# First full version of the macaron block (routed FFN, windowed attention, routed FFN) in raw Bass with hand-written semaphores

A Trainium2 kernel in raw Bass, reviewed for correctness before it was run.

## The reference

~~~python
import numpy as np
import jax
import jax.numpy as jnp
def _softmax(x, axis=-1):
    return jax.nn.softmax(x, axis=axis)
def _gelu(x):
    return jax.nn.gelu(x, approximate=True)
def _silu(x):
    return jax.nn.silu(x)
def _sigmoid(x):
    return jax.nn.sigmoid(x)
def _layernorm(x, axis=-1, eps=1e-05):
    m = jnp.mean(x, axis=axis, keepdims=True)
    v = jnp.var(x, axis=axis, keepdims=True)
    return (x - m) / jnp.sqrt(v + eps)
def _scatter_add(tgt, idx, src, axis=0):
    return tgt.at[idx].add(src)
def _segment_sum(src, seg, n):
    return jax.ops.segment_sum(src, seg, n)
kernel_name = 'mk_macaron_d1_jaxref_r4_77af8a'
def setup_inputs(seed: int=0):
    np.random.seed(seed)
    _w = jnp.asarray
    def _L0_attn_setup():
        import jax, jax.numpy as jnp
        import numpy as np
        import math
        B, S, HID = (2, 1000, 256)
        H, W, STRIDE = (16, 128, 64)
        D = HID // H
        key = jax.random.key(seed)
        ks = jax.random.split(key, 10)
        std = 0.02
        inp = {'hidden_states': jax.random.normal(ks[0], (B, S, HID), dtype=jnp.float32), 'Wq': jax.random.normal(ks[1], (HID, HID), dtype=jnp.float32) * std, 'bq': jnp.zeros((HID,), dtype=jnp.float32), 'Wk': jax.random.normal(ks[2], (HID, HID), dtype=jnp.float32) * std, 'bk': jnp.zeros((HID,), dtype=jnp.float32), 'Wv': jax.random.normal(ks[3], (HID, HID), dtype=jnp.float32) * std, 'bv': jnp.zeros((HID,), dtype=jnp.float32), 'Wo': jax.random.normal(ks[4], (HID, HID), dtype=jnp.float32) * std, 'bo': jnp.zeros((HID,), dtype=jnp.float32), 'pos_bias': jax.random.normal(ks[5], (H, W, W), dtype=jnp.float32) * std}
        return inp
    _L0_attn_in = _L0_attn_setup()
    def _L0_ffn_setup():
        import jax, jax.numpy as jnp
        import numpy as np
        D_MODEL = 256
        FFN_DIM = 512
        NUM_EXPERTS = 8
        NUM_GROUPS = 4
        EXPERTS_PER_GROUP = NUM_EXPERTS // NUM_GROUPS
        TOP_K = 2
        GROUPS_TOP_K = 1
        EPS = 1e-09
        def _topk_normalized(scores, k):
            vals, idx = jax.lax.top_k(scores, k)
            vals = vals / (jnp.sum(vals, axis=-1, keepdims=True) + EPS)
            return (vals, idx)
        key = jax.random.key(seed)
        ks = jax.random.split(key, 6)
        B, S = (2, 256)
        x = jax.random.normal(ks[0], (B, S, D_MODEL), dtype=jnp.float32)
        sd = 0.02
        macro_w = jax.random.normal(ks[1], (D_MODEL, NUM_GROUPS), dtype=jnp.float32) * sd
        micro_w = jax.random.normal(ks[2], (NUM_GROUPS, D_MODEL, EXPERTS_PER_GROUP), dtype=jnp.float32) * sd
        gate_w = jax.random.normal(ks[3], (NUM_EXPERTS, D_MODEL, FFN_DIM), dtype=jnp.float32) * sd
        up_w = jax.random.normal(ks[4], (NUM_EXPERTS, D_MODEL, FFN_DIM), dtype=jnp.float32) * sd
        down_w = jax.random.normal(ks[5], (NUM_EXPERTS, FFN_DIM, D_MODEL), dtype=jnp.float32) * sd
        return {'x': x, 'macro_w': macro_w, 'micro_w': micro_w, 'gate_w': gate_w, 'up_w': up_w, 'down_w': down_w}
    _L0_ffn_in = _L0_ffn_setup()
    _d = {'L0_attn_hidden_states': _L0_attn_in['hidden_states'], 'L0_attn_Wq': _L0_attn_in['Wq'], 'L0_attn_bq': _L0_attn_in['bq'], 'L0_attn_Wk': _L0_attn_in['Wk'], 'L0_attn_bk': _L0_attn_in['bk'], 'L0_attn_Wv': _L0_attn_in['Wv'], 'L0_attn_bv': _L0_attn_in['bv'], 'L0_attn_Wo': _L0_attn_in['Wo'], 'L0_attn_bo': _L0_attn_in['bo'], 'L0_attn_pos_bias': _L0_attn_in['pos_bias'], 'L0_ffn_macro_w': _L0_ffn_in['macro_w'], 'L0_ffn_micro_w': _L0_ffn_in['micro_w'], 'L0_ffn_gate_w': _L0_ffn_in['gate_w'], 'L0_ffn_up_w': _L0_ffn_in['up_w'], 'L0_ffn_down_w': _L0_ffn_in['down_w']}
    _x0 = _d['L0_attn_hidden_states']
    _d['L0_attn_hidden_states'] = jax.random.normal(jax.random.fold_in(jax.random.key(seed), 1), (8, 512, 256), dtype=_x0.dtype)
    del _x0
    return _d
def reference(L0_attn_hidden_states, L0_attn_Wq, L0_attn_bq, L0_attn_Wk, L0_attn_bk, L0_attn_Wv, L0_attn_bv, L0_attn_Wo, L0_attn_bo, L0_attn_pos_bias, L0_ffn_macro_w, L0_ffn_micro_w, L0_ffn_gate_w, L0_ffn_up_w, L0_ffn_down_w):
    def _L0_attn_ref(hidden_states, Wq, bq, Wk, bk, Wv, bv, Wo, bo, pos_bias):
        import jax, jax.numpy as jnp
        import numpy as np
        import math
        B, S, HID = (2, 1000, 256)
        H, W, STRIDE = (16, 128, 64)
        D = HID // H
        Bb, Ss, Hid = hidden_states.shape
        scale = 1.0 / math.sqrt(D)
        def split_heads(x):
            return x.reshape(Bb, Ss, H, D).transpose(0, 2, 1, 3)
        q = split_heads(hidden_states @ Wq + bq)
        k = split_heads(hidden_states @ Wk + bk)
        v = split_heads(hidden_states @ Wv + bv)
        n_win = (Ss - W) // STRIDE + 1
        starts = jnp.arange(n_win) * STRIDE
        idx = starts[:, None] + jnp.arange(W)
        qw = q[:, :, idx]
        kw = k[:, :, idx]
        vw = v[:, :, idx]
        scores = jnp.einsum('bhnqd,bhnkd->bhnqk', qw, kw) * scale + pos_bias[None, :, None]
        probs = jax.nn.softmax(scores, axis=-1)
        ow = jnp.einsum('bhnqk,bhnkd->bhnqd', probs, vw)
        flat = idx.reshape(-1)
        merged = jnp.zeros((Bb, H, Ss, D), dtype=ow.dtype).at[:, :, flat].add(ow.reshape(Bb, H, -1, D))
        counts = jnp.zeros((Ss,), dtype=jnp.float32).at[flat].add(1.0)
        ls = Ss - W
        qt, kt, vt = (q[:, :, ls:], k[:, :, ls:], v[:, :, ls:])
        st = jnp.einsum('bhqd,bhkd->bhqk', qt, kt) * scale + pos_bias[None]
        ot = jnp.einsum('bhqk,bhkd->bhqd', jax.nn.softmax(st, axis=-1), vt)
        merged = merged.at[:, :, ls:].add(ot)
        counts = counts.at[ls:].add(1.0)
        merged = merged / jnp.clip(counts, 1.0, None)[None, None, :, None]
        ctx = merged.transpose(0, 2, 1, 3).reshape(Bb, Ss, Hid)
        return ctx @ Wo + bo
    def _L0_ffn_ref(x, macro_w, micro_w, gate_w, up_w, down_w):
        import jax, jax.numpy as jnp
        import numpy as np
        D_MODEL = 256
        FFN_DIM = 512
        NUM_EXPERTS = 8
        NUM_GROUPS = 4
        EXPERTS_PER_GROUP = NUM_EXPERTS // NUM_GROUPS
        TOP_K = 2
        GROUPS_TOP_K = 1
        EPS = 1e-09
        def _topk_normalized(scores, k):
            vals, idx = jax.lax.top_k(scores, k)
            vals = vals / (jnp.sum(vals, axis=-1, keepdims=True) + EPS)
            return (vals, idx)
        B, S, D = x.shape
        T = B * S
        xf = x.reshape(T, D)
        macro_scores = jax.nn.sigmoid(xf @ macro_w)
        mv, mi = _topk_normalized(macro_scores, GROUPS_TOP_K)
        macro_full = jnp.sum(jax.nn.one_hot(mi, NUM_GROUPS, dtype=xf.dtype) * mv[..., None], axis=1)
        micro_scores = jax.nn.sigmoid(jnp.einsum('td,gde->tge', xf, micro_w))
        uv, ui = _topk_normalized(micro_scores, TOP_K)
        micro_full = jnp.sum(jax.nn.one_hot(ui, EXPERTS_PER_GROUP, dtype=xf.dtype) * uv[..., None], axis=2)
        w = (macro_full[:, :, None] * micro_full).reshape(T, NUM_EXPERTS)
        gate = jax.nn.silu(jnp.einsum('td,edf->tef', xf, gate_w))
        up = jnp.einsum('td,edf->tef', xf, up_w)
        h = gate * up
        out = jnp.einsum('te,tef,efd->td', w, h, down_w)
        return out.reshape(B, S, D)
    x = L0_attn_hidden_states
    x = x + 0.5 * _L0_ffn_ref(_layernorm(x, axis=-1), L0_ffn_macro_w, L0_ffn_micro_w, L0_ffn_gate_w, L0_ffn_up_w, L0_ffn_down_w)
    x = x + _L0_attn_ref(_layernorm(x, axis=-1), L0_attn_Wq, L0_attn_bq, L0_attn_Wk, L0_attn_bk, L0_attn_Wv, L0_attn_bv, L0_attn_Wo, L0_attn_bo, L0_attn_pos_bias)
    x = x + 0.5 * _L0_ffn_ref(_layernorm(x, axis=-1), L0_ffn_macro_w, L0_ffn_micro_w, L0_ffn_gate_w, L0_ffn_up_w, L0_ffn_down_w)
    return x
_drawn_inputs = setup_inputs
def setup_inputs(seed=0):
    import zlib
    import numpy as np
    out = dict(_drawn_inputs(seed))
    spreads = {'L0_attn_bq': (0.0, 0.8),
     'L0_attn_bk': (0.0, 0.8),
     'L0_attn_bv': (0.0, 0.1),
     'L0_attn_bo': (0.0, 0.1)}
    factors = {'L0_attn_Wq': 8.0,
     'L0_attn_Wk': 8.0,
     'L0_attn_Wv': 6.928,
     'L0_attn_pos_bias': 8.0,
     'L0_ffn_macro_w': 3.918,
     'L0_ffn_micro_w': 8.0,
     'L0_ffn_gate_w': 3.431,
     'L0_ffn_up_w': 3.39,
     'L0_ffn_down_w': 3.387}
    for name, (base, spread) in spreads.items():
        noise = np.random.default_rng([zlib.crc32(name.encode()), seed]).standard_normal(out[name].shape)
        drawn = base * np.exp(spread * noise) if base else spread * noise
        out[name] = jnp.asarray(drawn.astype(out[name].dtype))
    for name, factor in factors.items():
        out[name] = (out[name] * factor).astype(out[name].dtype)
    return out
~~~

## The kernel

A first version; none has passed the check yet.

The kernel keeps the residual of all 4096 tokens in SBUF and runs three layer-normed stages over it. Each FFN stage sorts tokens by their top group through an indirect scatter, runs only that group's two experts on up to 35 tiles in a software pipeline over all engines, and gathers the results back. The attention stage reuses the expert-weight memory, computes overlapping 128-token windows four heads at a time against a zero-padded key layout, and accumulates windows on GpSimd. Explicit semaphores order every hand-over, including steps on the Vector engine that depend on one another.

~~~python
import concourse.bass as bass
from concourse import mybir
from contextlib import ExitStack
F32 = mybir.dt.float32
I32 = mybir.dt.int32
ALU = mybir.AluOpType
ACT = mybir.ActivationFunctionType
AX = mybir.AxisListType
P = 128
B, S, D = 8, 512, 256
T = B * S
NT = T // P
TB = S // P
DC = D // P
F = 512
FC = F // P
G, E = 4, 2
NEXP = G * E
NS = NT + G - 1
NR = G + NEXP
RW = D + E
H, HD = 16, 16
W, STRIDE = 128, 64
NWIN = (S - W) // STRIDE + 1
HQ = 4
NQ = H // HQ
UNITS = NWIN * NQ
HS = 32
HC = P // HD
LN_EPS = 1e-5
TOPK_EPS = 1e-9
BIG = 3.0e38
def macaron_kernel(nc, x_in, Wq, bq, Wk, bk, Wv, bv, Wo, bo, pos_bias, macro_w, micro_w, gate_w, up_w, down_w, out):
    ctx = ExitStack()
    with ctx:
        def sb(name, shape, dt=F32):
            return ctx.enter_context(nc.sbuf_tensor(name, shape, dt))
        def sem(name):
            return ctx.enter_context(nc.semaphore(name))
        sorted_rows = nc.dram_tensor("sorted_rows", [NS * P, RW], F32, kind="Internal").ap()
        sorted_out = nc.dram_tensor("sorted_out", [NS * P, D], F32, kind="Internal").ap()
        res = sb("res", [P, NT, D])
        wgu = sb("wgu", [P, 2 * DC * NEXP * F])
        wd = sb("wd", [P, FC, NEXP, D])
        wg = wgu[:, 0:DC * NEXP * F].rearrange("p (c e f) -> p c e f", c=DC, e=NEXP)
        wu = wgu[:, DC * NEXP * F:].rearrange("p (c e f) -> p c e f", c=DC, e=NEXP)
        big = sb("big", [P, NS * RW])
        rows = big[:, :].rearrange("p (t r) -> p t r", r=RW)
        ident = sb("ident", [P, P])
        tri = sb("tri", [P, P])
        ones = sb("ones", [P, P])
        wr = sb("wr", [P, DC, NR])
        stats = sb("stats", [P, NT, 6])
        mean = sb("mean", [P, NT])
        rstd = sb("rstd", [P, NT])
        ln_t = sb("ln_t", [P, 4, NT])
        xn2 = sb("xn2", [P, 2, D])
        xs = sb("xs", [P, RW])[:]
        wts = sb("wts", [P, NS, E])
        rt = sb("rt", [P, 2, DC, P])
        sg = sb("sg", [P, NT, NR])
        oh = sb("oh", [P, G, NT])
        rsc = sb("rsc", [P, 8, NT])
        cnt = sb("cnt", [P, G, NT])
        pre = sb("pre", [P, G, NT])
        gsc = sb("gsc", [P, 4, G])
        gint = sb("gint", [P, 2, G], I32)
        posf = sb("posf", [P, NT])
        pos = sb("pos", [P, NT], I32)
        tile_no = sb("tile_no", [P, NS])
        tgrp_f = sb("tgrp_f", [P, 2, NS])
        tile_group = sb("tile_group", [P, NS], I32)
        xt = sb("xt", [P, DC, P])
        sl = sb("sl", [P, E, F])
        hb = sb("hb", [P, E, F])
        ht = sb("ht", [P, E, F])
        at = [0]
        def part(*shape):
            n = 1
            for k in shape:
                n *= k
            v = wgu[:, at[0]:at[0] + n]
            at[0] += n
            names = "abcd"[:len(shape)]
            if len(shape) > 1:
                v = v.rearrange(f"p ({' '.join(names)}) -> p {' '.join(names)}",
                                **{c: k for c, k in zip(names, shape)})
            return v
        nbias = part(H, W)
        wq_s, wk_s, wv_s = part(DC, D), part(DC, D), part(DC, D)
        wo_s = part(NQ, D)
        bv_s = part(D)
        xa = part(TB, D)
        xnt = part(DC, S)
        qt = part(DC, S)
        kt = part(DC, S)
        va = part(NWIN, H, HS)
        sbuf_s = part(2, HQ, W)
        prob = part(2, HQ, W)
        pt_s = part(2, HQ * W)
        nmax = part(2, HQ)
        rcp = sb("rcp", [P, NQ, W])[:]
        ct = sb("ct", [P, 2, NQ, W])
        ctxt = sb("ctxt", [P, NQ, S])
        inv_count = sb("inv_count", [P, S])[:]
        qkb = part(4, DC)
        km = big[:, 0:H * S].rearrange("p (h s) -> p h s", h=H)
        bank = [ctx.enter_context(nc.psum_tensor(f"bank{i}", [P, 512], F32)) for i in range(8)]
        const_made = sem("const_made")
        zero_made = sem("zero_made")
        rows_zeroed = sem("rows_zeroed")
        x_loaded = sem("x_loaded")
        wr_loaded = sem("wr_loaded")
        w_loaded = sem("w_loaded")
        stats_done = sem("stats_done")
        dve_step = sem("dve_step")
        act_step = sem("act_step")
        var_ready = sem("var_ready")
        std_ready = sem("std_ready")
        xn_ready = sem("xn_ready")
        rt_psum = sem("rt_psum")
        rt_ready = sem("rt_ready")
        logits_done = sem("logits_done")
        sig_ready = sem("sig_ready")
        onehot_ready = sem("onehot_ready")
        rank_done = sem("rank_done")
        pos_ready = sem("pos_ready")
        scattered = sem("scattered")
        xs_loaded = sem("xs_loaded")
        xt_psum = sem("xt_psum")
        xt_ready = sem("xt_ready")
        gu_done = sem("gu_done")
        silu_done = sem("silu_done")
        h_ready = sem("h_ready")
        ht_psum = sem("ht_psum")
        ht0_ready = sem("ht0_ready")
        ht1_ready = sem("ht1_ready")
        d_done = sem("d_done")
        y_ready = sem("y_ready")
        y_stored = sem("y_stored")
        w_taken = sem("w_taken")
        x2_ready = sem("x2_ready")
        y_gathered = sem("y_gathered")
        res_ready = sem("res_ready")
        out_stored = sem("out_stored")
        aw_loaded = sem("aw_loaded")
        pads_made = sem("pads_made")
        acon_ready = sem("acon_ready")
        xa_ready = sem("xa_ready")
        xnt_psum = sem("xnt_psum")
        xnt0_ready = sem("xnt0_ready")
        xnt1_ready = sem("xnt1_ready")
        proj_done = sem("proj_done")
        q_ready = sem("q_ready")
        k_ready = sem("k_ready")
        v_ready = sem("v_ready")
        km_loaded = sem("km_loaded")
        s_done = sem("s_done")
        sb_ready = sem("sb_ready")
        p_ready = sem("p_ready")
        pt_psum = sem("pt_psum")
        pt_ready = sem("pt_ready")
        pv_done = sem("pv_done")
        rcp_ready = sem("rcp_ready")
        ct_ready = sem("ct_ready")
        acc_zero = sem("acc_zero")
        acc_done = sem("acc_done")
        ctx_ready = sem("ctx_ready")
        o_done = sem("o_done")
        res_attn = sem("res_attn")
        step = {"dve": 0}
        block = ctx.enter_context(nc.Block())
        @block.sync
        def _(sp):
            for b in range(B):
                sp.dma_start(res[:, b * TB:(b + 1) * TB, :],
                             x_in[b].rearrange("(t p) d -> p t d", p=P)).then_inc(x_loaded, 16)
            sp.dma_start(wr[:, :, 0:G], macro_w.rearrange("(c p) g -> p c g", p=P)).then_inc(wr_loaded, 16)
            for g in range(G):
                sp.dma_start(wr[:, :, G + E * g:G + E * g + E],
                             micro_w[g].rearrange("(c p) e -> p c e", p=P)).then_inc(wr_loaded, 16)
            sp.wait_ge(zero_made, 1)
            sp.dma_start(sorted_rows.rearrange("(t p) r -> p t r", p=P), rows).then_inc(rows_zeroed, 16)
            def load_gate_up():
                for e in range(NEXP):
                    sp.dma_start(wg[:, :, e, :], gate_w[e].rearrange("(c p) f -> p c f", p=P)).then_inc(w_loaded, 16)
                    sp.dma_start(wu[:, :, e, :], up_w[e].rearrange("(c p) f -> p c f", p=P)).then_inc(w_loaded, 16)
            load_gate_up()
            for e in range(NEXP):
                sp.dma_start(wd[:, :, e, :], down_w[e].rearrange("(c p) n -> p c n", p=P)).then_inc(w_loaded, 16)
            def ffn(n):
                t0 = n * NS
                sp.wait_ge(scattered, 16 * NT * (n + 1))
                with sp.Fori(0, NS) as j:
                    sp.wait_ge(xt_psum, j + t0)
                    sp.wait_ge(w_taken, j + t0)
                    sp.dma_start(xs, sorted_rows[bass.ds(j * P, P), :]).then_inc(xs_loaded, 16)
            ffn(0)
            sp.wait_ge(y_ready, NS)
            sp.wait_ge(pads_made, 3)
            sp.dma_start(nbias, pos_bias.rearrange("h q k -> q h k")).then_inc(aw_loaded, 16)
            sp.dma_start(wq_s, Wq.rearrange("(c p) n -> p c n", p=P)).then_inc(aw_loaded, 16)
            sp.dma_start(wk_s, Wk.rearrange("(c p) n -> p c n", p=P)).then_inc(aw_loaded, 16)
            sp.dma_start(wv_s, Wv.rearrange("(c p) n -> p c n", p=P)).then_inc(aw_loaded, 16)
            sp.dma_start(bv_s, bv.partition_broadcast(P)).then_inc(aw_loaded, 16)
            sp.dma_start(qkb[:, 0, :], bq.rearrange("(c p) -> p c", p=P), allow_slow_non_contiguous=True).then_inc(aw_loaded, 16)
            sp.dma_start(qkb[:, 1, :], bk.rearrange("(c p) -> p c", p=P), allow_slow_non_contiguous=True).then_inc(aw_loaded, 16)
            for j in range(HQ):
                sp.dma_start(wo_s[HS * j:HS * j + HD, :, :],
                             Wo.rearrange("(q j i) n -> j i q n", q=NQ, j=HQ)[j]).then_inc(aw_loaded, 16)
            sp.dma_start(wo_s[HD:HD + 1, 0, :], bo.rearrange("(a n) -> a n", a=1)).then_inc(aw_loaded, 16)
            with sp.Fori(0, B) as b:
                sp.wait_ge(k_ready, b * DC + DC)
                sp.wait_ge(s_done, b * UNITS)
                for h in range(H):
                    r = HD * (h % HC)
                    sp.dma_start(km[r:r + HD, h, :], kt[r:r + HD, h // HC, :]).then_inc(km_loaded, 16)
            sp.wait_ge(res_attn, B * TB)
            load_gate_up()
            ffn(1)
            with sp.Fori(0, NT) as t:
                sp.wait_ge(res_ready, t + (NT + 1))
                sp.dma_start(out[bass.ds(t * P, P), :], res[:, bass.ds(t, 1), :]).then_inc(out_stored, 16)
            sp.wait_ge(out_stored, 16 * NT)
        @block.gpsimd
        def _(pool):
            pool.memset(big[:], 0.0).then_inc(zero_made, 1)
            pool.memset(ident[:], 0.0).then_inc(const_made, 1)
            pool.memset(tri[:], 1.0).then_inc(const_made, 1)
            pool.memset(ones[:], 1.0).then_inc(const_made, 1)
            pool.iota(tile_no[:], pattern=[[1, NS]], base=0, channel_multiplier=0,
                      allow_small_or_imprecise_dtypes=True).then_inc(const_made, 1)
            pool.wait_ge(const_made, 4)
            pool.affine_select(out=ident[:], in_=ident[:], compare_op=ALU.not_equal, fill=1.0, base=0,
                               pattern=[[-1, P]], channel_multiplier=1).then_inc(const_made, 1)
            pool.affine_select(out=tri[:], in_=tri[:], compare_op=ALU.is_gt, fill=0.0, base=0,
                               pattern=[[1, P]], channel_multiplier=-1).then_inc(const_made, 1)
            def scatter(n):
                pool.wait_ge(pos_ready, n + 1)
                if n == 0:
                    pool.wait_ge(rows_zeroed, 16)
                for t in range(NT):
                    pool.indirect_dma_start(sorted_rows, bass.IndirectOffsetOnAxis(ap=pos[:, t:t + 1], axis=0),
                                            rows[:, t, :], None).then_inc(scattered, 16)
            def ffn(n):
                t0 = n * NS
                def take_weights(j):
                    pool.wait_ge(xs_loaded, (j + (t0 + 1)) * 16)
                    at_ = wts[:, j, :] if type(j) is int else wts[:, bass.ds(j, 1), :].rearrange("p a e -> p (a e)")
                    pool.tensor_copy(at_, xs[:, D:RW]).then_inc(w_taken, 1)
                def store(j):
                    pool.wait_ge(y_ready, j + (t0 + 1))
                    pool.wait_ge(y_stored, (j + t0) * 16)
                    if type(j) is int:
                        pool.dma_start(sorted_out[j * P:(j + 1) * P, :], rows[:, j, 0:D]).then_inc(y_stored, 16)
                    else:
                        pool.dma_start(sorted_out[bass.ds(j * P, P), :], rows[:, bass.ds(j, 1), 0:D]).then_inc(y_stored, 16)
                take_weights(0)
                take_weights(1)
                with pool.Fori(2, NS) as j:
                    take_weights(j)
                    store(j - 2)
                store(NS - 2)
                store(NS - 1)
            def gather(n):
                pool.wait_ge(y_stored, 16 * NS * (n + 1))
                for t in range(NT):
                    if t or n:
                        pool.wait_ge(y_gathered, 16 * (t + n * NT))
                    pool.indirect_dma_start(rows[:, t, 0:D], None, sorted_out,
                                            bass.IndirectOffsetOnAxis(ap=pos[:, t:t + 1], axis=0)).then_inc(y_gathered, 16)
            scatter(0)
            ffn(0)
            pool.wait_ge(y_ready, NS)
            pool.memset(va[:], 0.0).then_inc(pads_made, 1)
            pool.memset(wo_s[:], 0.0).then_inc(pads_made, 1)
            pool.wait_ge(pads_made, 2)
            pool.memset(va[:, :, 0, HD:HD + 1], 1.0).then_inc(pads_made, 1)
            last = S // STRIDE
            for k in range(last):
                n_over = (1 if k in (0, last - 1) else 2) + (1 if k >= last - 2 else 0)
                pool.memset(inv_count[:, k * STRIDE:(k + 1) * STRIDE], 1.0 / n_over).then_inc(acon_ready, 1)
            gather(0)
            pool.wait_ge(res_ready, NT)
            pool.memset(km[:], 0.0).then_inc(pads_made, 1)
            with pool.Fori(0, B) as b:
                pool.wait_ge(o_done, b * TB)
                pool.memset(ctxt[:], 0.0).then_inc(acc_zero, 1)
                pool.wait_ge(acc_zero, b + 1)
                for n in range(NWIN):
                    pool.wait_ge(ct_ready, b * NWIN + n + 1)
                    if n:
                        pool.wait_ge(acc_done, b * NWIN + n)
                    win = ctxt[:, :, n * STRIDE:n * STRIDE + W]
                    pool.tensor_tensor(win, win, ct[:, n % 2], ALU.add).then_inc(acc_done, 1)
                pool.wait_ge(acc_done, b * NWIN + NWIN)
                pool.tensor_tensor(ctxt[:], ctxt[:], inv_count.unsqueeze(1).to_broadcast([P, NQ, S]),
                                   ALU.mult).then_inc(ctx_ready, 1)
            scatter(1)
            ffn(1)
            gather(1)
        @block.scalar
        def _(act):
            def std(n):
                nc.scalar.preload_act_table(ACT.Sqrt)
                act.wait_ge(var_ready, n + 1)
                nc.scalar.activation(ln_t[:, 0, :], ln_t[:, 1, :], ACT.Sqrt).then_inc(std_ready, 1)
            def route(n):
                with act.Fori(0, NT // 2) as i:
                    for k in range(2):
                        act.wait_ge(rt_psum, i * 2 + (n * NT + k + 1))
                        nc.scalar.copy(rt[:, k], bank[k][:, 0:D].rearrange("p (c t) -> p c t", c=DC)).then_inc(rt_ready, 1)
                nc.scalar.preload_act_table(ACT.Sigmoid)
                act.wait_ge(logits_done, NT * (n + 1))
                nc.scalar.activation(sg[:], bank[2][:, 0:NT * NR].rearrange("p (t r) -> p t r", r=NR),
                                     ACT.Sigmoid).then_inc(sig_ready, 1)
            def ffn(n):
                t0 = n * NS
                def silu(j, e):
                    act.wait_ge(gu_done, j * E + (t0 * E + e + 1))
                    act.wait_ge(h_ready, j * E + (t0 * E + e - 1))
                    nc.scalar.activation(sl[:, e], bank[2 * e][:], ACT.Silu).then_inc(silu_done, 1)
                def silu_first(e):
                    act.wait_ge(gu_done, t0 * E + e + 1)
                    nc.scalar.activation(sl[:, e], bank[2 * e][:], ACT.Silu).then_inc(silu_done, 1)
                def xt_evac(j):
                    act.wait_ge(xt_psum, j + (t0 + 1))
                    nc.scalar.copy(xt[:], bank[7][:, 0:D].rearrange("p (c t) -> p c t", c=DC)).then_inc(xt_ready, 1)
                def ht_evac(j):
                    act.wait_ge(ht_psum, j * E + (t0 * E + 1))
                    nc.scalar.copy(ht[:, 0], bank[4][:]).then_inc(ht0_ready, 1)
                nc.scalar.preload_act_table(ACT.Silu)
                xt_evac(0)
                silu_first(0)
                silu_first(1)
                xt_evac(1)
                ht_evac(0)
                with act.Fori(1, NS - 1) as j:
                    silu(j, 0)
                    silu(j, 1)
                    xt_evac(j + 1)
                    ht_evac(j)
                silu(NS - 1, 0)
                silu(NS - 1, 1)
                ht_evac(NS - 1)
            std(0)
            route(0)
            ffn(0)
            std(1)
            nc.scalar.preload_act_table(ACT.Exp)
            act.wait_ge(aw_loaded, 16 * (8 + HQ))
            nc.scalar.mul(qkb[:, 2, :], qkb[:, 0, :], -1.0 / HD ** 0.5).then_inc(act_step, 1)
            act.wait_ge(act_step, 1)
            with act.Fori(0, B) as b:
                act.wait_ge(xnt_psum, b * DC + 1)
                nc.scalar.copy(xnt[:, 0, :], bank[6][:]).then_inc(xnt0_ready, 1)
                for m in range(DC):
                    act.wait_ge(proj_done, b * 11 + (m + 1))
                    nc.scalar.activation(qt[:, m, :], bank[6 + m][:], ACT.Identity, bias=qkb[:, 2, m:m + 1],
                                         scale=-1.0 / HD ** 0.5).then_inc(q_ready, 1)
                for u in range(UNITS):
                    act.wait_ge(sb_ready, b * UNITS + (u + 1))
                    if u >= 2:
                        act.wait_ge(pt_psum, b * UNITS + (u - 1))
                    for h in range(HQ):
                        a = nc.scalar.activation(prob[:, u % 2, h], sbuf_s[:, u % 2, h], ACT.Exp,
                                                 bias=nmax[:, u % 2, h:h + 1], scale=-1.0)
                    a.then_inc(p_ready, 1)
            std(2)
            route(1)
            ffn(1)
        @block.tensor
        def _(pe):
            def transpose(dst, src):
                return nc.tensor.transpose(dst, src, ident[:])
            def route(n):
                for_lg = bank[2]
                with pe.Fori(0, NT // 2) as i:
                    for k in range(2):
                        pe.wait_ge(x2_ready, i * 2 + (n * NT + k + 1))
                        pe.wait_ge(rt_ready, i * 2 + n * NT)
                        for c in range(DC):
                            tr = transpose(bank[k][:, c * P:(c + 1) * P],
                                           xn2[:, k, c * P:(c + 1) * P])
                        tr.then_inc(rt_psum, 1)
                    for k in range(2):
                        pe.wait_ge(rt_ready, i * 2 + (n * NT + k + 1))
                        for c in range(DC):
                            mm = nc.tensor.matmul(for_lg[:, bass.ds((i * 2 + k) * NR, NR)], rt[:, k, c, :], wr[:, c, :],
                                                  start=(c == 0), stop=(c == DC - 1))
                        mm.then_inc(logits_done, 1)
                pe.wait_ge(onehot_ready, n + 1)
                nc.tensor.matmul(bank[3][:, 0:G * NT], tri[:], oh[:].rearrange("p g t -> p (g t)"), start=True, stop=True)
                nc.tensor.matmul(bank[4][:, 0:G * NT], ones[:], oh[:].rearrange("p g t -> p (g t)"),
                                 start=True, stop=True).then_inc(rank_done, 1)
            def ffn(n):
                t0 = n * NS
                def tx(j):
                    pe.wait_ge(xs_loaded, (j + (t0 + 1)) * 16)
                    pe.wait_ge(xt_ready, j + t0)
                    for c in range(DC):
                        tr = transpose(bank[7][:, c * P:(c + 1) * P], xs[:, c * P:(c + 1) * P])
                    tr.then_inc(xt_psum, 1)
                def gate_up(j, g, e, first=False):
                    pe.wait_ge(xt_ready, j + (t0 + 1))
                    if not first:
                        pe.wait_ge(h_ready, j * E + (t0 * E + e - 1))
                    for bk_, w in ((bank[2 * e], wg), (bank[2 * e + 1], wu)):
                        for c in range(DC):
                            mm = nc.tensor.matmul(bk_[:], xt[:, c, :],
                                                  w[:, c, bass.ds(g * E + e, 1), :].rearrange("p a f -> p (a f)"),
                                                  start=(c == 0), stop=(c == DC - 1))
                    mm.then_inc(gu_done, 1)
                def th(j, e):
                    pe.wait_ge(h_ready, j * E + (t0 * E + e + 1))
                    pe.wait_ge((ht0_ready, ht1_ready)[e], j + t0)
                    for f in range(FC):
                        tr = transpose(bank[4 + e][:, f * P:(f + 1) * P], hb[:, e, f * P:(f + 1) * P])
                    tr.then_inc(ht_psum, 1)
                def down(j, g, e):
                    pe.wait_ge((ht0_ready, ht1_ready)[e], j + (t0 + 1))
                    if e == 0:
                        pe.wait_ge(y_ready, j + t0)
                    for f in range(FC):
                        mm = nc.tensor.matmul(bank[6][:, 0:D], ht[:, e, f * P:(f + 1) * P],
                                              wd[:, f, bass.ds(g * E + e, 1), :].rearrange("p a n -> p (a n)"),
                                              start=(e == 0 and f == 0), stop=(e == E - 1 and f == FC - 1))
                    if e == E - 1:
                        mm.then_inc(d_done, 1)
                def group(j):
                    at_ = tile_group[0:1, j:j + 1] if type(j) is int else tile_group[0:1, bass.ds(j, 1)]
                    return pe.value_load(at_, min_val=0, max_val=G - 1)
                pe.wait_ge(pos_ready, n + 1)
                pe.wait_ge(w_loaded, 16 * (3 if n == 0 else 5) * NEXP)
                tx(0)
                g0 = group(0)
                gate_up(0, g0, 0, first=True)
                gate_up(0, g0, 1, first=True)
                tx(1)
                th(0, 0)
                with pe.Fori(1, NS - 1) as j:
                    ga = group(j)
                    gb = group(j - 1)
                    gate_up(j, ga, 0)
                    th(j - 1, 1)
                    down(j - 1, gb, 0)
                    gate_up(j, ga, 1)
                    tx(j + 1)
                    th(j, 0)
                    down(j - 1, gb, 1)
                j = NS - 1
                ga, gb = group(j), group(j - 1)
                gate_up(j, ga, 0)
                th(j - 1, 1)
                down(j - 1, gb, 0)
                gate_up(j, ga, 1)
                th(j, 0)
                down(j - 1, gb, 1)
                th(j, 1)
                down(j, ga, 0)
                down(j, ga, 1)
            pe.wait_ge(const_made, 6)
            pe.wait_ge(wr_loaded, 16 * (1 + G))
            route(0)
            ffn(0)
            pe.wait_ge(aw_loaded, 16 * (8 + HQ))
            pe.wait_ge(pads_made, 4)
            with pe.Fori(0, B) as b:
                for c in range(DC):
                    pe.wait_ge(xa_ready, b * TB + TB)
                    if c == 0:
                        pe.wait_ge(res_attn, b * TB)
                    for t in range(TB):
                        tr = transpose(bank[6 + c][:, t * P:(t + 1) * P], xa[:, t, c * P:(c + 1) * P])
                    tr.then_inc(xnt_psum, 1)
                pe.wait_ge(xnt0_ready, b + 1)
                pe.wait_ge(xnt1_ready, b + 1)
                for i, (w, m) in enumerate([(wq_s, 0), (wq_s, 1), (wk_s, 0), (wk_s, 1)]):
                    if i >= 2:
                        pe.wait_ge(q_ready, b * DC + (i - 1))
                    for c in range(DC):
                        mm = nc.tensor.matmul(bank[6 + m][:], w[:, c, m * P:(m + 1) * P], xnt[:, c, :],
                                              start=(c == 0), stop=(c == DC - 1))
                    mm.then_inc(proj_done, 1)
                for n in range(NWIN):
                    if n < 2:
                        pe.wait_ge(k_ready, b * DC + (n + 1))
                    else:
                        pe.wait_ge(v_ready, b * NWIN + (n - 1))
                    for c in range(DC):
                        mm = nc.tensor.matmul(bank[6 + n % 2][:, 0:D], xnt[:, c, n * STRIDE:n * STRIDE + W], wv_s[:, c, :],
                                              start=(c == 0), stop=(c == DC - 1))
                    mm.then_inc(proj_done, 1)
                def scores(u):
                    n, q = divmod(u, NQ)
                    if u == 0:
                        pe.wait_ge(km_loaded, (b + 1) * (16 * H))
                        pe.wait_ge(q_ready, (b + 1) * DC)
                    if u >= 2:
                        pe.wait_ge(sb_ready, b * UNITS + (u - 1))
                    nc.tensor.matmul(bank[u % 2][:].rearrange("p (h k) -> p h k", h=HQ),
                                     qt[:, q * HQ // HC, n * STRIDE:n * STRIDE + W],
                                     km[:, q * HQ:(q + 1) * HQ, n * STRIDE:n * STRIDE + W],
                                     start=True, stop=True).then_inc(s_done, 1)
                def turn(u):
                    pe.wait_ge(p_ready, b * UNITS + (u + 1))
                    if u >= 2:
                        pe.wait_ge(pt_ready, b * UNITS + (u - 1))
                    for h in range(HQ):
                        tr = transpose(bank[2 + u % 2][:, h * W:(h + 1) * W], prob[:, u % 2, h])
                    tr.then_inc(pt_psum, 1)
                def values(u):
                    n, q = divmod(u, NQ)
                    if u == 0:
                        pe.wait_ge(v_ready, (b + 1) * NWIN)
                    if n and q == 0:
                        pe.wait_ge(ct_ready, b * NWIN + n)
                    pe.wait_ge(pt_ready, b * UNITS + (u + 1))
                    for h in range(HQ):
                        nc.tensor.matmul(bank[4][HS * h:HS * (h + 1), q * W:(q + 1) * W], va[:, n, q * HQ + h, :],
                                         pt_s[:, u % 2, h * W:(h + 1) * W], start=True, stop=True)
                        mm = nc.tensor.matmul(bank[5][HS * h:HS * (h + 1), q * W:(q + 1) * W], ones[:, 0:HS],
                                              pt_s[:, u % 2, h * W:(h + 1) * W], start=True, stop=True)
                    mm.then_inc(pv_done, 1)
                scores(0)
                scores(1)
                for u in range(UNITS):
                    turn(u)
                    if u + 2 < UNITS:
                        scores(u + 2)
                    if u:
                        values(u - 1)
                values(UNITS - 1)
                pe.wait_ge(ctx_ready, b + 1)
                for t in range(TB):
                    if t >= 2:
                        pe.wait_ge(res_attn, b * TB + (t - 1))
                    for q in range(NQ):
                        mm = nc.tensor.matmul(bank[6 + t % 2][:, 0:D], ctxt[:, q, t * P:(t + 1) * P], wo_s[:, q, :],
                                              start=(q == 0), stop=(q == NQ - 1))
                    mm.then_inc(o_done, 1)
            route(1)
            ffn(1)
        @block.vector
        def _(dve):
            steps = [0]
            def then(ins):
                steps[0] += 1
                ins.then_inc(dve_step, 1)
                dve.wait_ge(dve_step, steps[0])
            def bc(v, n):
                return v.unsqueeze(1).to_broadcast([P, n, v.shape[-1]])
            def layer_stats(n):
                with dve.Fori(0, NT) as t:
                    if n == 0:
                        pass
                    nc.vector.bn_stats(stats[:, bass.ds(t, 1), :].rearrange("p a s -> p (a s)"),
                                       res[:, bass.ds(t, 1), :].rearrange("p a d -> p (a d)")).then_inc(stats_done, 1)
                dve.wait_ge(stats_done, NT * (n + 1))
                a, v, d, dd = (ln_t[:, i, :] for i in range(4))
                then(nc.vector.tensor_tensor(a, stats[:, :, 1], stats[:, :, 4], ALU.add))
                then(nc.vector.tensor_scalar(mean[:], a, 0.5, None, ALU.mult))
                then(nc.vector.tensor_tensor(d, stats[:, :, 1], stats[:, :, 4], ALU.subtract))
                then(nc.vector.tensor_scalar(d, d, 0.5, None, ALU.mult))
                then(nc.vector.tensor_tensor(dd, d, d, ALU.mult))
                then(nc.vector.tensor_tensor(a, stats[:, :, 2], stats[:, :, 5], ALU.add))
                then(nc.vector.tensor_scalar(a, a, 1.0 / D, LN_EPS, ALU.mult, ALU.add))
                nc.vector.tensor_tensor(v, a, dd, ALU.add).then_inc(var_ready, 1)
                dve.wait_ge(std_ready, n + 1)
                then(nc.vector.reciprocal(rstd[:], a))
            def route(n):
                with dve.Fori(0, NT // 2) as i:
                    for k in range(2):
                        dve.wait_ge(rt_psum, i * 2 + n * NT)
                        t = i * 2 + k
                        for dst, done in ((xn2[:, k], x2_ready), (rows[:, bass.ds(t, 1), 0:D].rearrange("p a d -> p (a d)"), xn_ready)):
                            nc.vector.tensor_scalar(dst, res[:, bass.ds(t, 1), :].rearrange("p a d -> p (a d)"),
                                                    mean[:, bass.ds(t, 1)], rstd[:, bass.ds(t, 1)],
                                                    ALU.subtract, ALU.mult).then_inc(done, 1)
                dve.wait_ge(sig_ready, n + 1)
                best, left, den, u0, u1, t0, t1, mv = (rsc[:, i, :] for i in range(8))
                then(nc.vector.tensor_reduce(best, sg[:, :, 0:G], AX.X, ALU.max))
                then(nc.vector.tensor_tensor(oh[:, 0], sg[:, :, 0], best, ALU.is_ge))
                then(nc.vector.tensor_scalar(left, oh[:, 0], -1.0, 1.0, ALU.mult, ALU.add))
                for g in range(1, G - 1):
                    then(nc.vector.tensor_tensor(t0, sg[:, :, g], best, ALU.is_ge))
                    then(nc.vector.tensor_tensor(oh[:, g], t0, left, ALU.mult))
                    then(nc.vector.tensor_tensor(left, left, oh[:, g], ALU.subtract))
                nc.vector.tensor_copy(oh[:, G - 1], left).then_inc(onehot_ready, 1)
                dve.wait_ge(onehot_ready, n + 1)
                for e, u in ((0, u0), (1, u1)):
                    then(nc.vector.tensor_tensor(u, oh[:, 0], sg[:, :, G + e], ALU.mult))
                    for g in range(1, G):
                        then(nc.vector.tensor_tensor(t0, oh[:, g], sg[:, :, G + E * g + e], ALU.mult))
                        then(nc.vector.tensor_tensor(u, u, t0, ALU.add))
                then(nc.vector.tensor_scalar(t0, best, TOPK_EPS, None, ALU.add))
                then(nc.vector.reciprocal(t1, t0))
                then(nc.vector.tensor_tensor(mv, best, t1, ALU.mult))
                then(nc.vector.tensor_tensor(t0, u0, u1, ALU.add))
                then(nc.vector.tensor_scalar(t0, t0, TOPK_EPS, None, ALU.add))
                then(nc.vector.reciprocal(t1, t0))
                then(nc.vector.tensor_tensor(mv, mv, t1, ALU.mult))
                then(nc.vector.tensor_tensor(rows[:, 0:NT, D], mv, u0, ALU.mult))
                then(nc.vector.tensor_tensor(rows[:, 0:NT, D + 1], mv, u1, ALU.mult))
                dve.wait_ge(rank_done, n + 1)
                then(nc.vector.tensor_copy(cnt[:], bank[4][:, 0:G * NT].rearrange("p (g t) -> p g t", g=G)))
                for g in range(G):
                    then(nc.vector.tensor_tensor_scan(pre[:, g], ones[:, 0:NT], cnt[:, g], 0.0, ALU.mult, ALU.add))
                need, base = gsc[:, 0], gsc[:, 1]
                then(nc.vector.tensor_scalar(gint[:, 0], pre[:, :, NT - 1], float(P - 1), None, ALU.add))
                then(nc.vector.tensor_single_scalar(gint[:, 1], gint[:, 0], 7, ALU.arith_shift_right))
                then(nc.vector.tensor_copy(need, gint[:, 1]))
                then(nc.vector.memset(base, 0.0))
                for g in range(1, G):
                    then(nc.vector.tensor_tensor(base[:, g:g + 1], base[:, g - 1:g], need[:, g - 1:g], ALU.add))
                then(nc.vector.tensor_scalar(gsc[:, 2], base, float(P), None, ALU.mult))
                then(nc.vector.tensor_tensor(pre[:], pre[:], cnt[:], ALU.subtract))
                then(nc.vector.tensor_tensor(pre[:], pre[:], bank[3][:, 0:G * NT].rearrange("p (g t) -> p g t", g=G), ALU.add))
                then(nc.vector.tensor_tensor(pre[:], pre[:], gsc[:, 2].unsqueeze(2).to_broadcast([P, G, NT]), ALU.add))
                then(nc.vector.tensor_tensor(pre[:], pre[:], oh[:], ALU.mult))
                then(nc.vector.tensor_reduce(posf[:], pre[:].rearrange("p g t -> p t g"), AX.X, ALU.add))
                then(nc.vector.tensor_copy(pos[:], posf[:]))
                a, b_ = tgrp_f[:, 0], tgrp_f[:, 1]
                then(nc.vector.tensor_scalar(a, tile_no[:], base[:, 1:2], None, ALU.is_ge))
                for g in range(2, G):
                    then(nc.vector.tensor_scalar(b_, tile_no[:], base[:, g:g + 1], None, ALU.is_ge))
                    then(nc.vector.tensor_tensor(a, a, b_, ALU.add))
                nc.vector.tensor_copy(tile_group[:], a).then_inc(pos_ready, 1)
            def ffn(n):
                t0 = n * NS
                def at_tile(j, lo, hi):
                    if type(j) is int:
                        return rows[:, j, lo:hi]
                    return rows[:, bass.ds(j, 1), lo:hi].rearrange("p a d -> p (a d)")
                def weight(j, e):
                    if type(j) is int:
                        return wts[:, j, e:e + 1]
                    return wts[:, bass.ds(j, 1), e:e + 1].rearrange("p a d -> p (a d)")
                def product(j, e, first=False):
                    dve.wait_ge(silu_done, j * E + (t0 * E + e + 1))
                    if not first:
                        dve.wait_ge(ht_psum, j * E + (t0 * E + e - 1))
                    nc.vector.scalar_tensor_tensor(out=hb[:, e], in0=bank[2 * e + 1][:], scalar=weight(j, e),
                                                   in1=sl[:, e], op0=ALU.mult, op1=ALU.mult).then_inc(h_ready, 1)
                def ht_evac(j):
                    dve.wait_ge(ht_psum, j * E + (t0 * E + 2))
                    nc.vector.tensor_copy(ht[:, 1], bank[5][:]).then_inc(ht1_ready, 1)
                def y_evac(j):
                    dve.wait_ge(d_done, j + (t0 + 1))
                    nc.vector.tensor_copy(at_tile(j, 0, D), bank[6][:, 0:D]).then_inc(y_ready, 1)
                dve.wait_ge(w_taken, t0 + 1)
                product(0, 0, first=True)
                product(0, 1, first=True)
                with dve.Fori(1, NS - 1) as j:
                    ht_evac(j - 1)
                    dve.wait_ge(w_taken, j + (t0 + 1))
                    product(j, 0)
                    product(j, 1)
                    y_evac(j - 1)
                j = NS - 1
                ht_evac(j - 1)
                dve.wait_ge(w_taken, j + (t0 + 1))
                product(j, 0)
                product(j, 1)
                y_evac(j - 1)
                ht_evac(j)
                y_evac(j)
                with dve.Fori(0, NT) as t:
                    dve.wait_ge(y_gathered, (t + (n * NT + 1)) * 16)
                    nc.vector.scalar_tensor_tensor(out=res[:, bass.ds(t, 1), :], in0=rows[:, bass.ds(t, 1), 0:D], scalar=0.5,
                                                   in1=res[:, bass.ds(t, 1), :], op0=ALU.mult, op1=ALU.add).then_inc(res_ready, 1)
            dve.wait_ge(x_loaded, 16 * B)
            dve.wait_ge(const_made, 6)
            dve.wait_ge(zero_made, 1)
            dve.wait_ge(rows_zeroed, 16)
            layer_stats(0)
            route(0)
            ffn(0)
            dve.wait_ge(res_ready, NT)
            layer_stats(1)
            dve.wait_ge(aw_loaded, 16 * (8 + HQ))
            then(nc.vector.tensor_scalar(nbias[:], nbias[:], -1.0, None, ALU.mult))
            with dve.Fori(0, B) as b:
                if True:
                    dve.wait_ge(xnt_psum, b * DC)
                for t in range(TB):
                    nc.vector.tensor_scalar(xa[:, t, :], res[:, bass.ds(b * TB + t, 1), :].rearrange("p a d -> p (a d)"),
                                            mean[:, bass.ds(b * TB + t, 1)], rstd[:, bass.ds(b * TB + t, 1)],
                                            ALU.subtract, ALU.mult).then_inc(xa_ready, 1)
                dve.wait_ge(xnt_psum, b * DC + DC)
                nc.vector.tensor_copy(xnt[:, 1, :], bank[7][:]).then_inc(xnt1_ready, 1)
                dve.wait_ge(km_loaded, b * (16 * H))
                for m in range(DC):
                    dve.wait_ge(proj_done, b * 11 + (DC + m + 1))
                    nc.vector.tensor_scalar(kt[:, m, :], bank[6 + m][:], qkb[:, 1, m:m + 1], None, ALU.add).then_inc(k_ready, 1)
                for n in range(NWIN):
                    dve.wait_ge(proj_done, b * 11 + (2 * DC + n + 1))
                    nc.vector.tensor_tensor(va[:, n, :, 0:HD], bank[6 + n % 2][:, 0:D].rearrange("p (h i) -> p h i", h=H),
                                            bv_s.rearrange("p (h i) -> p h i", h=H), ALU.add).then_inc(v_ready, 1)
                def biased(u):
                    dve.wait_ge(s_done, b * UNITS + (u + 1))
                    if u >= 2:
                        dve.wait_ge(p_ready, b * UNITS + (u - 1))
                    for h in range(HQ):
                        i = nc.vector.tensor_tensor_reduce(out=sbuf_s[:, u % 2, h], in0=bank[u % 2][:, h * W:(h + 1) * W],
                                                           in1=nbias[:, (u % NQ) * HQ + h], scale=1.0, scalar=BIG,
                                                           op0=ALU.add, op1=ALU.min, accum_out=nmax[:, u % 2, h:h + 1])
                    i.then_inc(sb_ready, 1)
                def pt_evac(u):
                    dve.wait_ge(pt_psum, b * UNITS + (u + 1))
                    if u >= 2:
                        dve.wait_ge(pv_done, b * UNITS + (u - 1))
                    nc.vector.tensor_copy(pt_s[:, u % 2], bank[2 + u % 2][:]).then_inc(pt_ready, 1)
                def normalise(n):
                    dve.wait_ge(pv_done, b * UNITS + (n + 1) * NQ)
                    nc.vector.reciprocal(rcp[:], bank[5][:].rearrange("p (q k) -> p q k", q=NQ)).then_inc(rcp_ready, 1)
                    dve.wait_ge(rcp_ready, b * NWIN + (n + 1))
                    if n >= 2:
                        dve.wait_ge(acc_done, b * NWIN + (n - 1))
                    nc.vector.scalar_tensor_tensor(out=ct[:, n % 2], in0=bank[4][:].rearrange("p (q k) -> p q k", q=NQ),
                                                   scalar=2.0 if n == NWIN - 1 else 1.0, in1=rcp[:],
                                                   op0=ALU.mult, op1=ALU.mult).then_inc(ct_ready, 1)
                biased(0)
                biased(1)
                for u in range(UNITS):
                    pt_evac(u)
                    if u + 2 < UNITS:
                        biased(u + 2)
                    if u % NQ == 1 and u > NQ:
                        normalise(u // NQ - 1)
                normalise(NWIN - 1)
                for t in range(TB):
                    dve.wait_ge(o_done, b * TB + (t + 1))
                    tile = res[:, bass.ds(b * TB + t, 1), :].rearrange("p a d -> p (a d)")
                    i = nc.vector.tensor_tensor(tile, bank[6 + t % 2][:, 0:D], tile, ALU.add)
                    i.then_inc(res_attn, 1)
            layer_stats(2)
            route(1)
            ffn(1)
_INS = ['L0_attn_hidden_states', 'L0_attn_Wq', 'L0_attn_bq', 'L0_attn_Wk', 'L0_attn_bk', 'L0_attn_Wv', 'L0_attn_bv',
        'L0_attn_Wo', 'L0_attn_bo', 'L0_attn_pos_bias', 'L0_ffn_macro_w', 'L0_ffn_micro_w', 'L0_ffn_gate_w',
        'L0_ffn_up_w', 'L0_ffn_down_w']
def kernel(**inputs):
    import numpy as _np
    import concourse.bacc as _bacc
    from concourse import mybir as _mybir
    from concourse.bass_utils import run_bass_kernel_spmd as _run
    nc = _bacc.Bacc("TRN2", target_bir_lowering=False, num_devices=1)
    arrays, args = {}, []
    for name in _INS:
        a = _np.ascontiguousarray(inputs[name])
        arrays[f"in_{name}"] = a
        args.append(nc.dram_tensor(f"in_{name}", a.shape, _mybir.dt.from_np(a.dtype), kind="ExternalInput").ap())
    args.append(nc.dram_tensor("out_0", (T, D), F32, kind="ExternalOutput").ap())
    macaron_kernel(nc, *args)
    r = _run(nc, [arrays], core_ids=[0])
    return r.results[0]["out_0"].reshape(B, S, D)
~~~

## The check

The check is the build for the chip, then a run in the instruction-level simulator with its race detector on. The run must end, and the outputs must be finite and agree with the reference within bounds. The ways it can end:

A. it passes
B. a data race: two accesses to the same memory (SBUF, PSUM or DRAM) that nothing orders, a PSUM bank conflict among them
C. a semaphore race: a wait that different increments can meet, or an increment or clear that is not ordered with a wait and can change what the wait sees
D. deadlock or hang: instructions wait on each other for ever, whether the build finds the cycle, the simulator stops, or the run times out
E. NaN or inf turns up in an output or on the way
F. wrong values: finite, but they differ from the reference by more than the check allows
G. a read of memory that was never written or still holds another tile's data, or an access out of bounds
H. the build refuses the kernel: no space, an operand or instruction that the hardware rules do not allow, or a check of the builder such as low-precision accumulation
I. the chip stops the program with an error

## The review, before the run

**Space.** The SBUF tensors sum to about 210,470 bytes per partition, under the roughly 208 KiB usable. The `part` views use 15,632 of `wgu`'s 16,384 elements. `km` needs 8192 of `big`'s 9030. PSUM is eight full banks.

**FFN pipeline.**
- `gate_up(j, ., e)` waits `h_ready` at 2j+e-1, which is `product(j-1, e)`. That frees banks 2e and 2e+1.
- `th` waits `ht0_ready`/`ht1_ready`, `down` waits `y_ready`, and `tx` waits `xt_ready`.
- `xs` is reloaded only after `xt_psum` and `w_taken`.
- `xt` is overwritten only after `silu(j, 1)` has waited for both gate/up groups.
- Totals per pass are 70 for `gu_done`, `h_ready` and `ht_psum`, and 35 for `y_ready`, which matches `t0`.
- GpSimd's `store(j - 2)` lags enough that `take_weights` never waits on a tile the PE cannot reach. No cycle found.

**Attention.**
- `proj_done` is 4 + 7 = 11 per batch, as used.
- `values` at a new window waits `ct_ready`. `normalise(0)` runs at u=5 after `turn(5)` and `scores(7)`, both ahead of `values(4)` on the PE, so there is no cycle.
- Double buffers `sbuf_s`, `prob`, `pt_s` and `ct` each wait for the consumer two units back.
- `km` is zeroed before `pads_made` reaches 4. The PE waits for that, and the key DMAs follow through `k_ready`.

**DMA counts.** `aw_loaded` gets 7+4+1 = 12 transfers. `w_loaded` reaches 24 and then 40 transfers. Loads sharing a semaphore are awaited in full; `y_gathered` and `y_stored` are serialised.

**Aliases.** `va` and `wo_s` are cleared after `y_ready` reaches NS. The second weight load waits `res_attn` at 32. `rows` is gathered into only after `y_stored`, is cleared as `km` only after `res_ready` reaches NT, and is written again after attention only after `o_done`.

**Numerics.** The even/odd variance merge is right. Negated scores with a min reduction give exp(s - max). Window counts 1, 2, 3, 2 and the doubled last window match the reference. Tie handling matches top_k. The bo row comes from the ones column of head 0.

**Semaphores nobody waits on.** `xn_ready` and `acon_ready` are incremented only. The `rows` writes are covered by the later `pos_ready`. `inv_count` is covered by the later GpSimd memset behind `acc_zero`. Both rely on in-order completion within an engine.

**Doubtful: residual after attention.** Dependent Vector steps are otherwise ordered by a semaphore: `then(...)`, `stats_done`, `onehot_ready`, `rcp_ready`, and `dve.wait_ge(res_ready, NT)` before `layer_stats(1)`. The attention loop ends with `nc.vector.tensor_tensor(tile, bank[6 + t % 2][:, 0:D], tile, ALU.add)` incrementing `res_attn`. Then `layer_stats(2)` starts `bn_stats` on `res` with no wait on `res_attn`.

For the last batch, b=7:
- The PE waits `res_attn` at 29 before output tile 2 and at 30 before output tile 3. Through `o_done`, tiles 28 and 29 are therefore ordered.
- Tiles 30 and 31 are covered by nothing. SP waits `res_attn` at 32, but the Vector engine does not.
- The `bn_stats` reads at t=30 and t=31 are read-after-write on one engine with only program order between them.

The Trainium skill's VectorE page says the pipeline drain does not make such a read safe. About 30 instructions separate the pair, and that page also reports that one intervening op removes the stale read. Values would probably be right, but a detector that counts only semaphores should report the pair.

**Second doubt.** The 32 scatters into `sorted_rows` are in flight together. Their rows are distinct, but a detector that takes the whole tensor as the footprint would object.

**Smaller doubts.** DMA shapes [128, 256] against [128, 1, 256], and matmul outputs starting at partition 96.

The place that deserves the least trust is the hand-over of `res` from the attention loop to `layer_stats(2)`.

Chances: A 23%, B 57%, C 3%, D 3%, E 1%, F 4%, G 2%, H 6%, I 1%.

Forecast: B

## The result

The version failed with a data race.

~~~text
RaceCondition: Single-core race (core 0)
READ(res) without proper synchronization with prior op WRITE(res) which is DVE instruction #2648, but this READ is only synchronized with DVE instructions through #2647.
Prior Instruction I-3817 : DVE TensorTensor wait:S[o_done]>=R[DVE_tmp_3398] out=[dt.float32@res_set:R[DVE_tmp_3389][[8192, 128], [1, 256]]] in=[dt.float32@bank6_set:[[512, 128], [1, 256]], dt.float32@res_set:R[DVE_tmp_3389][[8192, 128], [1, 256]]] op=AluOpType.add  update:S[res_attn]++1
Current Instruction I-3829 : DVE BNStats out=[dt.float32@stats_set:R[DVE_tmp_3840][[192, 128], [1, 6]]] in=[dt.float32@res_set:R[DVE_tmp_3834][[8192, 128], [1, 256]]]  update:S[stats_done]++1
~~~

## The repair

A later version passed the same check. Against the failing version:

~~~diff
--- before.py
+++ after.py
@@ -168,6 +168,8 @@
         ctx_ready = sem("ctx_ready")
         o_done = sem("o_done")
         res_attn = sem("res_attn")
+        batch_open = sem("batch_open")
+        unit_open = sem("unit_open")
         step = {"dve": 0}
         block = ctx.enter_context(nc.Block())
         @block.sync
@@ -210,8 +212,8 @@
                              Wo.rearrange("(q j i) n -> j i q n", q=NQ, j=HQ)[j]).then_inc(aw_loaded, 16)
             sp.dma_start(wo_s[HD:HD + 1, 0, :], bo.rearrange("(a n) -> a n", a=1)).then_inc(aw_loaded, 16)
             with sp.Fori(0, B) as b:
+                sp.wait_ge(s_done, b * UNITS)
                 sp.wait_ge(k_ready, b * DC + DC)
-                sp.wait_ge(s_done, b * UNITS)
                 for h in range(H):
                     r = HD * (h % HC)
                     sp.dma_start(km[r:r + HD, h, :], kt[r:r + HD, h // HC, :]).then_inc(km_loaded, 16)
@@ -285,6 +287,7 @@
             pool.memset(km[:], 0.0).then_inc(pads_made, 1)
             with pool.Fori(0, B) as b:
                 pool.wait_ge(o_done, b * TB)
+                pool.sem_inc(batch_open, 1)
                 pool.memset(ctxt[:], 0.0).then_inc(acc_zero, 1)
                 pool.wait_ge(acc_zero, b + 1)
                 for n in range(NWIN):
@@ -701,6 +704,7 @@
                     dve.wait_ge(s_done, b * UNITS + (u + 1))
                     if u >= 2:
                         dve.wait_ge(p_ready, b * UNITS + (u - 1))
+                    dve.sem_inc(unit_open, 1)
                     for h in range(HQ):
                         i = nc.vector.tensor_tensor_reduce(out=sbuf_s[:, u % 2, h], in0=bank[u % 2][:, h * W:(h + 1) * W],
                                                            in1=nbias[:, (u % NQ) * HQ + h], scale=1.0, scalar=BIG,
@@ -734,6 +738,7 @@
                     tile = res[:, bass.ds(b * TB + t, 1), :].rearrange("p a d -> p (a d)")
                     i = nc.vector.tensor_tensor(tile, bank[6 + t % 2][:, 0:D], tile, ALU.add)
                     i.then_inc(res_attn, 1)
+            dve.wait_ge(res_attn, B * TB)
             layer_stats(2)
             route(1)
             ffn(1)
~~~

## Which parts matter

Each of these was run through the same check:

- only the part of the repair at lines 171 to 171 (from `step = {"dve": 0}`) of the failing version: failed with a data race, as before
- only the part of the repair at lines 213 to 214 (from `sp.wait_ge(k_ready, b * DC + DC)`) of the failing version: failed with a data race, as before
- only the part of the repair at lines 737 to 737 (from `layer_stats(2)`) of the failing version: passed the check

## Why

The fault is a missing wait between the attention loop and `layer_stats(2)` on the Vector engine. The last step of each batch adds the projected attention output into `res`:

`i = nc.vector.tensor_tensor(tile, bank[6 + t % 2][:, 0:D], tile, ALU.add)`

It then increments `res_attn`. Directly after the loop, `layer_stats(2)` runs `bn_stats` on `res`, tile by tile. In the failing version, no `res_attn` wait stands on the Vector engine between the two.

Most of these writes are ordered by a detour through the tensor engine. Inside a batch, it runs `pe.wait_ge(res_attn, b * TB + (t - 1))` for t = 2 and t = 3. At the start of the next batch it runs `pe.wait_ge(res_attn, b * TB)`. Its `o_done` increments then carry that knowledge back to `dve.wait_ge(o_done, b * TB + (t + 1))`. For b = 0 to 6, the following trip therefore covers all four tiles.

There is no trip after b = 7:

- Before output tile 2 the tensor engine waits for `res_attn` at 29, and before tile 3 at 30.
- The Vector engine's last `o_done` wait, for 32, therefore proves the writes of tiles 0 to 29.
- Tiles 30 and 31 have only program order before their reads.

The message fits this. The prior write reads `bank6_set`, so its t is even. In the last batch, the t = 0 write (tile 28) is ordered, which leaves t = 2, tile 30. The tool's "only synchronized with DVE instructions through #2647" agrees with knowledge that stops just short of that write. The read is the `BNStats` that updates `stats_done`.

The repair is this line before `layer_stats(2)`:

`dve.wait_ge(res_attn, B * TB)`

B * TB is 32, the total number of `res_attn` increments, so the wait passes only when every residual add has completed. Applied alone, this part passed the check. It cures the fault, because it orders the real dependency. It is also the same shape as `dve.wait_ge(res_ready, NT)`, which already stands before `layer_stats(1)`.

The other parts do not remove the race. Declaring `batch_open` and `unit_open` alone failed as before. So did swapping the `s_done` and `k_ready` waits on the sync engine. The two `sem_inc` lines were not run alone. No printed line waits on either new semaphore, and the check passes without them, so they are not needed for it.

The evidence leaves three things open. The value of the register that addresses the `BNStats` read is not printed. If the detector compares actual bytes, the reported read is trip t = 30, but its footprint rule is not shown. How the tool numbers Vector instructions is not shown either. What the `sem_inc` lines and the swapped waits were meant to gain cannot be told from these runs.

## On a chip

Harm on a chip looks unlikely but is not excluded. The Trainium skill's VectorE page says the drain does not make a same-engine read-after-write safe, yet reports that one intervening Vector op removed the stale reads it measured. By the code's order, 31 Vector ops stand between the write and the read of tile 30, and likewise for tile 31; this case was not run on a chip.

## The review in hindsight

The review was right in letter and in place. The deciding step was to count the indirect ordering for the last batch instead of trusting it: "The PE waits `res_attn` at 29 before output tile 2 and at 30 before output tile 3." From that it concluded "Tiles 30 and 31 are covered by nothing." It also noticed that the wait for 32 sits on the sync engine and that the Vector engine has none. The `bank6_set` operand in the message points to tile 30, one of the two tiles it named.

It also kept two risks apart: it expected values that are probably right and a detector that still objects. The detector did object; the values of the failing version are not shown.

Its second doubt, that the 32 scatters in flight might be reported, is closed by the run in which line 737 alone passed. That run also clears the smaller doubts about DMA shapes and matmul outputs at partition 96, as far as this check goes. No real flaw in the review bears on the result.

## What to carry to other kernels

When a buffer is written in a loop and read after it, ask which wait proves the last trip's writes. Back-pressure waits in the next trip can cover every trip except the final one. Program order on one Vector engine did not satisfy this check, and the Trainium skill's VectorE page does not treat the drain as a visibility fence. Before each phase that rereads the buffer, put a wait for the full increment count on the engine that reads; a wait on another engine helped only where its own increments came back.
